# A change to a kernel

A Trainium2 kernel in raw Bass. Each change is traced through the code before it is run; then its result is given, and at the end why.

## The inputs

From the reference program:

~~~python
kernel_name = 'mk_prb_d1_jaxref_r4_5be171'
~~~

The reference program's inputs, by name, type and shape:

~~~text
L0_attn_x: float32 [8, 512, 256]
L0_attn_WQ: float32 [256, 256]
L0_attn_WK: float32 [256, 256]
L0_attn_WV: float32 [256, 256]
L0_attn_WO: float32 [256, 256]
L0_ffn_Wq: float32 [16, 256, 64]
L0_ffn_Wk: float32 [16, 256, 64]
L0_ffn_Wv: float32 [16, 8, 256, 64]
L0_ffn_Wo: float32 [16, 8, 64, 256]
L0_ffn_Wsel_v: float32 [16, 8, 256]
L0_ffn_Wsel_o: float32 [16, 8, 256]
L0_ffn_ln1_g: float32 [256]
L0_ffn_ln1_b: float32 [256]
L0_ffn_ln2_g: float32 [256]
L0_ffn_ln2_b: float32 [256]
L0_ffn_W1: float32 [256, 1024]
L0_ffn_b1: float32 [1024]
L0_ffn_W2: float32 [1024, 256]
L0_ffn_b2: float32 [256]
~~~

## The kernel

This version passes the check below. Parts that the changes do not touch are left out, as marked.

~~~python
from contextlib import ExitStack
import concourse.bass as bass
from concourse import mybir
B, S, D = 8, 512, 256
H = 16
CA = D // H
P, E = 64, 8
F = 1024
NROT = 32
HALF = NROT // 2
EPS = 1e-5
NP = 128
TT = S // NP
KC = D // NP
FC = F // NP
HP = H // 2
# ... lines 17 to 20 left out
STK = 6 * CA
STRIP = 2 * CA
BIG = 1e30
SIG_ONE = 17.4
PAIRS = B * HP
SLOTS = 8
UNITS = 2 * SLOTS
PRO, FIRST, INNER, LAST, TAIL = range(5)
# ... lines 29 to 65 left out
        return kind in (INNER, LAST, TAIL)
    if job[0] in AHEAD:
        return kind in (PRO, FIRST, INNER)
    return kind in (FIRST, INNER, LAST)
# ... lines 70 to 79 left out
def w_at(kind, it, job):
    i = W_BASE[kind] + W_JOBS[kind].index(job)
    return i % 2, it * (NW // 2) + i // 2, it * NW + i
# ... lines 83 to 88 left out
        if kind in (FIRST, INNER, LAST):
# ... lines 90 to 101 left out
def build(nc, x, wqk, wv, wo, w_out, w1, w2, b1, rows, ident, ident_h, mask, rope, rank, out):
# ... lines 103 to 111 left out
    with ExitStack() as ctx:
        def sb(name, shape, dt=f32):
            return ctx.enter_context(nc.sbuf_tensor(name, shape, dt))
        def sem(name):
            return ctx.enter_context(nc.semaphore(name))
        ident_sb = sb("ident_sb", [NP, NP])
# ... lines 118 to 121 left out
        b1_sb = sb("b1_sb", [NP, FC])
        zero_hb = sb("zero_hb", [NP, S], bf16)
        primer = sb("primer", [1, 8])
        wq_st = sb("wq_st", [NP, KC * NPROJ])
        st = sb("st", [NP, 2, 2 * S])
        wq_h = sb("wq_h", [NP, KC, NPROJ], f32r)
        wq_l = sb("wq_l", [NP, KC, NPROJ], f32r)
        wv_h = sb("wv_h", [NP, 2, KC, S], f32r)
        wv_l = sb("wv_l", [NP, 2, KC, S], f32r)
        wo_h = sb("wo_h", [NP, E, D], f32r)
        wo_l = sb("wo_l", [NP, E, D], f32r)
        xx = sb("xx", [NP, 2, 2, KC, S // 2], f32r)
# ... lines 134 to 137 left out
        go = sb("go", [NP, E, S])
# ... lines 139 to 143 left out
        q_h = sb("q_h", [NP, S], f32r)
        q_l = sb("q_l", [NP, S], f32r)
        k_h = sb("k_h", [NP, S], f32r)
        k_l = sb("k_l", [NP, S], f32r)
# ... lines 148 to 156 left out
        probs = sb("probs", [NP, 2, 2, S])
# ... lines 158 to 161 left out
        u_h = sb("u_h", [NP, 2, S], f32r)
        u_l = sb("u_l", [NP, 2, S], f32r)
        a_out = sb("a_out", [4 * STRIP, S])
# ... lines 165 to 169 left out
        best = sb("best", [NP, TT * 4])
        rest = rot[:, 0].rearrange("q t g c -> q g t c")
        pe8 = pt_e[:].rearrange("q j t s -> q (j t) s")
        pc8 = pt_c[:].rearrange("q j t s -> q (j t) s")
        def rows_view(ap):
            return ap.rearrange("q a (c n) -> q (a c) n", n=D)
        x_sb = [rows_view(pc8[:, 2 * i:2 * i + 2]) for i in range(2)]
        xn = [rows_view(pc8[:, 4 + 2 * i:6 + 2 * i]) for i in range(2)]
# ... lines 178 to 190 stand in the diff
        scale = oo[:, 1]
# ... lines 192 to 198 stand in the diff
        tbank = bank[4:6]
        wbank = bank[6:8]
        consts_in = sem("consts_in")
        zeroed = sem("zeroed")
        xa_in = [sem("xa_in0"), sem("xa_in1")]
        wq_in = sem("wq_in")
        st_in = [sem("st_in0"), sem("st_in1")]
        wsplit_step = sem("wsplit_step")
        wq_split = sem("wq_split")
        wv_split = [sem("wv_split0"), sem("wv_split1")]
        wo_split = [sem("wo_split0"), sem("wo_split1")]
        norm_step = sem("norm_step")
# ... lines 211 to 225 left out
        w_full = sem("w_full")
# ... lines 227 to 244 left out
        u_ready = sem("u_ready")
        uh_done = sem("uh_done")
        ul_done = sem("ul_done")
        o_done = sem("o_done")
        y_free = sem("y_free")
        a_stored = sem("a_stored")
        den_in = sem("den_in")
        rden_made = sem("rden_made")
        rden_out = sem("rden_out")
# ... lines 254 to 259 stand in the diff
        s1_ready = sem("s1_ready")
        acc_ready = sem("acc_ready")
        resid_ready = sem("resid_ready")
        fin_step = sem("fin_step")
        fin_ready = sem("fin_ready")
        out_stored = sem("out_stored")
        cbank = {"w0": bank[6], "w1": bank[7], "y0": bank[2], "y1": bank[3],
                 "f0": bank[4], "f1": bank[5], "z0": bank[0], "z1": bank[1]}
        def s1T_at(b):
            return max(0, 2 * b - 1)
        def wo_at(b):
            return 2 * b + 2 if b < B - 1 else 2 * b + 1
        block = ctx.enter_context(nc.Block())
        @block.sync
        def _(sp):
            for dst, src in ((ident_sb[:], ident), (ident_hb[:], ident_h), (mask_sb[:], mask), (rope_sb[:], rope),
                             (rank_sb[:], rank), (b1_sb[:], b1)):
# ... lines 277 to 279 left out
            def load_wv(p, j):
                sp.dma_start(st[:, j], wv[bass.ds(p, 1), :, j].rearrange("o q c -> (o q) c")).then_inc(st_in[j], 16)
            def load_wo(p, j):
                sp.dma_start(st[:, j], wo[bass.ds(p, 1), :, j].rearrange("o q c -> (o q) c")).then_inc(st_in[j], 16)
# ... lines 284 to 305 left out
            def load_x(b, half):
                sp.dma_start(xx.bitcast(f32)[:, half].rearrange("q l k c -> q (l k c)"), xs_d[bass.ds(b, 1), half].rearrange("o q c -> (o q) c")).then_inc(x_in[half], 16)
# ... lines 308 to 322 left out
            def v_full(kind, it, i):
                sp.wait_ge(w_full, w_at(kind, it, ("V", i))[2] + 1)
# ... lines 325 to 328 left out
            def load_scale(it):
                sp.wait_ge(rden_stored, it * 64 + 64)
                for j in range(2):
                    sp.dma_start(scale[j * P:(j + 1) * P, :], scale_d[j].rearrange("t a c -> (t a c)").unsqueeze(0).to_broadcast([P, S])).then_inc(scale_in, 16)
            def body(p, b, kind, before=None, after=None, weights=False, more=False):
                it = p * B + b
                if weights:
                    sp.wait_ge(wq_split, p + 1)
                    load_wq(p + 1)
                    for j in range(2):
                        sp.wait_ge(wo_split[j], p + 1)
                        load_wv(p + 1, j)
                if before is not None:
                    store_a(*before, kind, it)
                    sp.wait_ge(u_ready, it * E - E // 2)
# ... lines 344 to 356 left out
                if before is not None:
                    sp.wait_ge(u_ready, it * E)
# ... lines 359 to 367 left out
            def middle(p):
                with sp.Fori(1, B - 2) as b:
                    body(p, b, INNER, before=(p, b - 1), after=(p, b + 2))
            def ends(p):
                body(p, B - 2, INNER, before=(p, B - 3), after=(p + 1, 0), weights=True)
                body(p, B - 1, INNER, before=(p, B - 2), after=(p + 1, 1), more=True)
            body(0, 0, FIRST, after=(0, 2))
            middle(0)
            ends(0)
            with sp.Fori(1, HP - 1) as p:
                body(p, 0, INNER, before=(p - 1, B - 1), after=(p, 2))
                middle(p)
# ... lines 380 to 387 stand in the diff
            sp.wait_ge(v_ready, 8 * PAIRS)
            sp.dma_start(w_out_sb, w_out).then_inc(c_in, 16)
            store_a(HP - 1, B - 1, TAIL, PAIRS - 1)
# ... lines 391 to 403 stand in the diff
                        sp.dma_start((aT, aT_late)[g][:, k], a_d[b, g, k * HP // 2:(k + 1) * HP // 2, :, 0:CA, :].rearrange("p j c s -> (p j) c s")).then_inc(aT_in, 16)
                    sp.dma_start(rden_b[:, k], rden_d[b, k * HP:(k + 1) * HP].unsqueeze(1).to_broadcast([HP, CA, S])).then_inc(aT_in, 16)
            sp.wait_ge(rden_made, 1)
            sp.dma_start(rden_d.rearrange("b h s -> (b h) s"), rden_all).then_inc(rden_out, 16)
            sp.wait_ge(rden_out, 16)
            sp.wait_ge(ul_done, E * PAIRS)
            sp.wait_ge(o_done, E * PAIRS)
            load_aT(0)
            for b in range(B):
                if b + 1 < B:
                    sp.wait_ge(c_full["w1"], wo_at(b) + 1)
                    load_aT(b + 1)
                sp.wait_ge(fin_ready, b + 1)
                sp.dma_start(out_v[b], fin).then_inc(out_stored, 16)
                if b + 2 < B:
                    load = sp.dma_start(x_c[b % 2], x_v[b + 2])
                    load.then_inc(xc_in[b % 2], 16)
            sp.wait_ge(out_stored, B * 16)
        @block.gpsimd
        def _(pool):
            nc.gpsimd.memset(zero_hb[:], 0.0).then_inc(zeroed, 1)
# ... lines 425 to 428 left out
            def halves(high, low, src, zeros, step, done):
                nc.gpsimd.tensor_tensor(high, src, zeros, ALU.add).then_inc(wsplit_step, 1)
                pool.wait_ge(wsplit_step, step)
                nc.gpsimd.tensor_tensor(low, src, high.bitcast(f32), ALU.subtract).then_inc(done, 1)
            def split_wq(p):
                pool.wait_ge(wq_in, 16 * p + 16)
                halves(wq_h[:], wq_l[:], wq_st[:].rearrange("q (k n) -> q k n", k=KC),
                       zero_hb[:, None, 0:NPROJ].to_broadcast([NP, KC, NPROJ]), 5 * p + 1, wq_split)
            def split_wv(p, j):
                pool.wait_ge(st_in[j], 32 * p + 16)
                halves(wv_h[:, j], wv_l[:, j], st[:, j].rearrange("q (k n) -> q k n", k=KC),
                       zero_hb[:, None, :].to_broadcast([NP, KC, S]), 5 * p + 2 + j, wv_split[j])
            def split_wo(p, j):
                pool.wait_ge(st_in[j], 32 * p + 32)
                es = slice(j * E // 2, (j + 1) * E // 2)
# ... lines 444 to 449 stand in the diff
                    low = nc.gpsimd.tensor_tensor(x_low[b % 2][k], y_sb[:, b, k], x_high[b % 2][k].bitcast(f32), ALU.subtract)
                low.then_inc(xl_ready, 1)
            early = {0: lambda: split_wq(0), 1: lambda: split_wv(0, 0), 2: lambda: split_wv(0, 1),
                     3: lambda: split_wo(0, 0), 4: lambda: split_wo(0, 1)}
            for b in range(B):
                split_x(b)
                if b in early:
                    early[b]()
            def body(kind, it, p=None, wv_next=False, wo_now=False):
# ... lines 459 to 461 left out
                def proj_done():
                    for t in (TT - 2, TT - 1):
                        at, prior, _ = w_at(kind, it, ("P", t))
# ... lines 465 to 468 left out
                def do(job):
                    name, e = job
                    if name == "VC":
                        if kind != FIRST:
                            pool.wait_ge(w_full, w_at(kind, it, ("AT", 0))[2] + 1)
                        pool.wait_ge(v_ready, it * 8 + 8)
                        nc.gpsimd.tensor_tensor(v_sb[:].rearrange("q t j c -> q (t j c)"), v_next[:].rearrange("q t j c -> q (t j c)"), zero_hb[:], ALU.add).then_inc(vc_ready, 1)
                    elif name == "UL":
                        of = it - 1 if kind != TAIL else it
                        pool.wait_ge(uh_done, of * E + e + 1)
                        nc.gpsimd.tensor_tensor(u_l[:, e % 2], uf[:, e % 2], u_h.bitcast(f32)[:, e % 2], ALU.subtract).then_inc(ul_done, 1)
                    elif name == "RP":
# ... lines 481 to 484 left out
                        if e == 0:
                            nc.gpsimd.tensor_tensor(rot[:, 0], a, cos, ALU.mult)
                            nc.gpsimd.tensor_tensor(rot[:, 1], c, sin, ALU.mult)
                        else:
                            nc.gpsimd.tensor_tensor(rot[:, 2], a, sin, ALU.mult)
                            nc.gpsimd.tensor_tensor(rot[:, 3], c, cos, ALU.mult).then_inc(pool_step, 1)
                    elif name == "RS":
                        step(1)
                        nc.gpsimd.tensor_tensor(a, rot[:, 0], rot[:, 1], ALU.subtract)
                        nc.gpsimd.tensor_tensor(c, rot[:, 2], rot[:, 3], ALU.add).then_inc(rope_ready, 1)
                    elif name == "RA":
                        pool.wait_ge(part_high, n * 2 + 1)
                        pool.wait_ge(rope_ready, n + 1)
                        nc.gpsimd.tensor_tensor(rest, src, part[:, :, :, 0, :], ALU.subtract).then_inc(pool_step, 1)
                    elif name == "PC":
                        step(2)
                        pool.wait_ge(part_high, n * 2 + 2)
                        nc.gpsimd.tensor_tensor(part[:, :, :, 2, :], rest, part[:, :, :, 1, :], ALU.subtract).then_inc(pool_step, 1)
                for s in range(SLOTS):
                    for job in fill(kind, POOL_FILL, s):
# ... lines 505 to 510 stand in the diff
                if wo_now:
                    pool.wait_ge(o_done, it * E)
                    split_wo(p, 1)
                if wv_next:
                    for j in range(2):
                        pool.wait_ge(w_full, w_at(kind, it, ("V", 5 + 2 * j))[2] + 1)
                        split_wv(p + 1, j)
            body(PRO, 0)
            body(FIRST, 0)
            with pool.Fori(1, B - 2) as b:
                body(INNER, b)
            body(INNER, B - 2, 0, wv_next=True)
            body(INNER, B - 1)
            with pool.Fori(1, HP - 1) as p:
                body(INNER, p * B, p, wo_now=True)
                with pool.Fori(1, B - 2) as b:
                    body(INNER, p * B + b)
                body(INNER, p * B + (B - 2), p, wv_next=True)
                body(INNER, p * B + (B - 1))
            body(INNER, PAIRS - B, HP - 1, wo_now=True)
            with pool.Fori(1, B - 1) as b:
# ... lines 532 to 550 stand in the diff
            pe.wait_ge(zeroed, 3)
            def turn_in(b):
                pe.wait_ge(xn_ready, b + 1)
                for k in range(KC):
                    i = b % 2 * KC + k
                    if b > 1:
                        pe.wait_ge(a_free[i], b // 2)
                    for t in range(TT):
                        mm = nc.tensor.transpose(bank[i][:, t * NP:(t + 1) * NP], xn[b % 2][:, t, k * NP:(k + 1) * NP], ident_sb[:])
                    mm.then_inc(a_full[i], 1)
# ... lines 561 to 564 left out
            def three(out, chunks):
                n = 0
                for lh, ll, rh, rl in chunks:
                    for lhs, rhs in ((lh, rh), (lh, rl), (ll, rh)):
                        n += 1
                        last = nc.tensor.matmul(out, lhs, rhs, start=n == 1, stop=n == 3 * len(chunks))
                return last
            def scores(s, n, first=False, low_ready=lambda i: None):
# ... lines 573 to 576 left out
                if s % 2 == 0:
                    for i, (q, k) in enumerate(((q_h, k_h), (q_l, k_h), (q_h, k_l))):
                        if i > 0:
                            low_ready(i - 1)
                        for j in range(2):
                            rows_j = slice(j * P, (j + 1) * P)
                            mm = nc.tensor.matmul(sbank[j][:], q[rows_j, qs], k[rows_j, :], start=i == 0, stop=i == 2)
                            if i == 2:
                                mm.then_inc(s_full, 1)
# ... lines 586 to 589 left out
            def body(kind, it):
# ... lines 591 to 601 left out
                def turn(s):
                    for j in range(2):
                        o = t_bank(j, ("turn", s))
                        pe.wait_ge(exp_done, it * UNITS + 2 * s + j + 1)
                        for c in range(TT if s % 2 == 0 else s // 2 + 1):
                            mm = nc.tensor.transpose(o[:, c * NP:(c + 1) * NP], probs[:, s % 2, j, c * NP:(c + 1) * NP], ident_sb[:])
# ... lines 608 to 623 left out
                def turn_heads(i):
                    o = w_bank(("QK", i))
                    pe.wait_ge(rope_ready, n + 1)
                    for t in range(TT):
                        mm = nc.tensor.transpose(o[:, t * NP:(t + 1) * NP], raw[:, t, i * NP:(i + 1) * NP], ident_sb[:])
                    mm.then_inc(w_full, 1)
                def turn_stack(i):
                    o = t_bank(i, ("ST", i))
                    pe.wait_ge(stack_ready, n + 1)
                    for g in range(2):
                        for t in range(TT):
                            mm = nc.tensor.transpose(o.bitcast(bf16)[0:STK, (g * TT + t) * NP:(g * TT + t + 1) * NP],
# ... lines 636 to 643 left out
                def attend():
# ... lines 645 to 647 left out
                    for k in range(TT):
                        for j in range(2):
                            mm = nc.tensor.matmul(o[j * P:(j + 1) * P, :], v_sb[:, k, j, :], pt_e[:, j, k, :], start=k == 0, stop=k == TT - 1)
                    mm.then_inc(w_full, 1)
                def attend_causal():
# ... lines 653 to 655 left out
                    for ks in ((0, 1), (3, 2)):
                        for g, k in enumerate(ks):
                            for j in range(2):
                                c = slice((2 * g + j) * STRIP, (2 * g + j + 1) * STRIP)
                                mm = nc.tensor.matmul(o[c, k * NP:S], va[:, k, j, :], pt_c[:, j, k, k * NP:S], start=k < 2, stop=k > 1, skip_group_check=True)
                    mm.then_inc(w_full, 1)
                def mix(e):
# ... lines 663 to 668 left out
                    for i in range(KC):
                        c = slice(i * NP, (i + 1) * NP)
                        for k, (w, u) in enumerate(((wo_h, u_h), (wo_h, u_l), (wo_l, u_h))):
                            mm = nc.tensor.matmul(ybank[i][:], w[:, e, c], u[:, e % 2], start=e == 0 and k == 0, stop=e == E - 1 and k == 2,
                                                  skip_group_check=True)
# ... lines 674 to 696 left out
                def stack_turned():
                    for i in range(2):
                        if kind == FIRST:
                            pe.wait_ge(t_free[i], t_at(PRO, 0, i, ("ST", i)) + 1)
                        elif kind == INNER or kind == LAST:
                            pe.wait_ge(t_free[i], t_at(INNER, it, i, ("ST", i)) + 1 - NT[i])
# ... lines 703 to 724 left out
            pe.wait_ge(y_free, PAIRS + 1)
            pe.wait_ge(exp_done, PAIRS * UNITS)
            for i in range(2):
                at, prior, _ = w_at(TAIL, PAIRS - 1, (("AT", "AC")[i], 0))
                pe.wait_ge(w_free[at], prior + 1)
            for i in range(2):
                pe.wait_ge(t_free[i], t_at(LAST, PAIRS - 1, i, ("turn", 7)) + 1)
            def c_bank(name, at):
                if at > 0:
                    pe.wait_ge(c_free[name], at)
                return cbank[name]
            def turn_y(b):
                for i in range(2):
                    o = c_bank(f"y{i}", b)
                    for t in (2 * i, 2 * i + 1):
                        for k in range(KC):
                            mm = nc.tensor.transpose(o[:, (t % 2) * D + k * NP:(t % 2) * D + (k + 1) * NP], y_sb[:, b, k, t * NP:(t + 1) * NP], ident_sb[:])
                    mm.then_inc(c_full[f"y{i}"], 1)
            def turn_s1(b):
                pe.wait_ge(s1_ready, b + 1)
# ... lines 745 to 760 stand in the diff
                    for t in (2 * i, 2 * i + 1):
                        for k in range(chunks):
                            mm = nc.tensor.matmul(o[:, (t % 2) * D:(t % 2 + 1) * D], lhs[:, k, t * NP:(t + 1) * NP], w[:, k, :], start=k == 0, stop=k == chunks - 1)
# ... lines 764 to 782 stand in the diff
            nc.scalar.activation(primer[:, 0:1], ident_sb[0:1, 0:1], ACT.Copy).then_inc(a_stored, 16)
            def roots(n):
                act.wait_ge(var_ready, n + 1)
                nc.scalar.activation(root[:], var[:], ACT.Sqrt).then_inc(root_ready, 1)
            def turned_in(b):
                if b > 1:
                    act.wait_ge(xs_out[b % 2], 64 * (b // 2))
                for k in range(KC):
                    i = b % 2 * KC + k
                    act.wait_ge(a_full[i], b // 2 + 1)
                    nc.scalar.activation(y_sb[:, b, k, :], bank[i][:], ACT.Copy).then_inc(a_step, 1)
                    act.wait_ge(a_step, KC * b + k + 1)
                    nc.scalar.activation(x_high[b % 2][k], bank[i][:], ACT.Copy).then_inc(a_free[i], 1)
                    act.wait_ge(a_free[i], b // 2 + 1)
                    nc.scalar.activation(primer[:, 1:2], ident_sb[0:1, 0:1], ACT.Copy).then_inc(xh_ready, 1)
            for b in range(B):
                roots(b)
                turned_in(b)
            def exps(s, n):
                qt, w = s // 2, S if s % 2 == 0 else (s // 2 + 1) * NP
                for j in range(2):
                    act.wait_ge(nmax_ready, n * UNITS + 2 * s + j + 1)
                    kw = {"accum_out": den[:, qt, j:j + 1]} if s % 2 == 0 else {}
                    nc.scalar.activation(probs[:, s % 2, j, 0:w], sbank[j][:, 0:w], ACT.Exp, bias=nmax[:, 2 * s + j:2 * s + j + 1], **kw).then_inc(exp_done, 1)
            def body(kind, it):
# ... lines 808 to 814 left out
                def turned(s):
# ... lines 816 to 818 left out
                    for j in range(2):
                        act.wait_ge(t_full[j], t_at(kind, it, j, ("turn", s)) + 1)
                        nc.scalar.activation(dst[:, j, 0:m, qt * NP:(qt + 1) * NP], tbank[j][:, 0:m * NP].rearrange("q (c m) -> q c m", m=NP),
                                             ACT.Copy).then_inc(t_free[j], 1)
                def w_filled(job):
                    at, prior, total = w_at(kind, it, job)
                    act.wait_ge(w_full, total + 1)
                    return wbank[at], w_free[at]
                def do(job):
                    name, i = job
                    if name == "P":
# ... lines 830 to 833 left out
                        nc.scalar.activation(raw[:, i, :], o[:, 0:NPROJ], ACT.Copy).then_inc(free, 1)
# ... lines 835 to 846 left out
                    elif name == "PB":
                        act.wait_ge(pool_step, n * 3 + 2)
                        nc.scalar.activation(part[:, :, :, 1, :], rest, ACT.Copy).then_inc(part_high, 1)
                    elif name == "VN":
                        if kind != PRO:
                            act.wait_ge(va_ready, n)
                        nc.scalar.activation(va_next[:].rearrange("q t j c -> q t (j c)"), raw[:, :, NQK + 4 * CA:NQK + NA], ACT.Copy).then_inc(va_next_ready, 1)
                    elif name == "VA":
                        if kind != FIRST:
                            act.wait_ge(w_full, w_at(kind, it, ("AC", 0))[2] + 1)
                        act.wait_ge(va_next_ready, it + 1)
                        nc.scalar.activation(va[:, :, :, 0:CA], va_next[:], ACT.Copy).then_inc(va_ready, 1)
# ... lines 859 to 864 left out
                    elif name == "SK":
                        nc.scalar.activation(sk[:, :, 0:3, :], pk, ACT.Copy)
                        nc.scalar.activation(sk[:, :, 3:5, :], pk[:, :, 0:2, :], ACT.Copy)
                        nc.scalar.activation(sk[:, :, 5, :], pk[:, :, 0, :], ACT.Copy).then_inc(stack_ready, 1)
                    elif name == "QH":
                        o, _ = w_filled(("QK", i))
                        nc.scalar.activation((q_h, k_h)[i][:], o[:], ACT.Copy, scale=(P ** -0.5, 1.0)[i]).then_inc(qk_high, 1)
                    elif name == "SO":
                        act.wait_ge(t_full[i], t_at(kind, it, i, ("ST", i)) + 1)
                        nc.scalar.activation(stackT[:, 2 * i:2 * i + 2, :], tbank[i].bitcast(bf16)[0:STK, :].rearrange("q (g s) -> q g s", g=2),
                                             ACT.Copy, scale=(CA ** -0.5, 1.0)[i]).then_inc(t_free[i], 1)
                    elif name == "AC":
                        o, free = w_filled(job)
                        act.wait_ge(a_stored, 32 * of + 16)
                        nc.scalar.activation(a_out[:], o[:], ACT.Copy).then_inc(free, 1)
                    else:
                        act.wait_ge(u_ready, of * E + i + 1)
                        act.wait_ge(o_done, of * E + i - 1) if kind == TAIL or i > 1 else None
                        nc.scalar.activation(u_h[:, i % 2], uf[:, i % 2], ACT.Copy).then_inc(uh_done, 1)
# ... lines 884 to 889 left out
                for s in range(SLOTS):
                    if s < SLOTS - 1:
                        exps(s + 1, it)
                    elif kind != LAST:
                        exps(0, n)
                    for job in fill(kind, ACT_FILL, s):
                        do(job)
                    turned(s)
            body(PRO, 0)
            body(FIRST, 0)
            with act.Fori(1, PAIRS - 1) as it:
                body(INNER, it)
            body(LAST, PAIRS - 1)
            body(TAIL, PAIRS - 1)
# ... lines 904 to 923 stand in the diff
            dve.wait_ge(zeroed, 3)
            nc.vector.memset(primer[:, 2:3], 0.0).then_inc(y_free, 1)
            nc.vector.memset(rden[:], 0.0)
            nb = 0
            def made(ins):
                nonlocal nb
                nb += 1
                ins.then_inc(norm_step, 1)
                dve.wait_ge(norm_step, nb)
            def normalize(dst, src, n):
                for t in range(TT):
                    last = nc.vector.bn_stats(stats[:, t, :], src(t))
                made(last)
                for t in range(TT):
                    last = nc.vector.bn_aggr(mv[:, t, :], stats[:, t, :])
                made(last)
                nc.vector.tensor_scalar(var[:], mv[:, :, 1], EPS, None, ALU.add).then_inc(var_ready, 1)
                dve.wait_ge(root_ready, n + 1)
                made(nc.vector.reciprocal(rstd[:], root[:]))
                made(nc.vector.tensor_tensor(root[:], var[:], rstd[:], ALU.mult))
                made(nc.vector.tensor_tensor(root[:], root[:], rstd[:], ALU.mult))
                made(nc.vector.tensor_scalar(root[:], root[:], -0.5, 1.5, ALU.mult, ALU.add))
                made(nc.vector.tensor_tensor(rstd[:], rstd[:], root[:], ALU.mult))
                for t in range(TT):
                    last = nc.vector.tensor_scalar(dst[:, t, :], src(t), mv[:, t, 0:1], rstd[:, t:t + 1], ALU.subtract, ALU.mult)
                return last
            def norm_in(b):
                dve.wait_ge(xa_in[b % 2], 16 * (b // 2) + 16)
                if b > 1:
                    dve.wait_ge(a_full[b % 2 * KC + 1], b // 2)
                normalize(xn[b % 2], lambda t: x_sb[b % 2][:, t, :], b).then_inc(xn_ready, 1)
# ... lines 955 to 963 left out
            def body(kind, it):
                n = it + 1 if kind != PRO else 0
                of = it if kind == TAIL else it - 1
                def w_filled(job):
                    at, prior, total = w_at(kind, it, job)
                    dve.wait_ge(w_full, total + 1)
                    return wbank[at], w_free[at], prior + 1
                def v_gate(i):
# ... lines 972 to 978 left out
                    nc.vector.tensor_tensor(m, o[:].rearrange("q (c e) -> q c e", e=E), g, ALU.mult).then_inc(free, 1)
# ... lines 980 to 1020 left out
                def do(job):
# ... lines 1022 to 1026 left out
                    elif name == "QL":
                        o, free, _ = w_filled(("QK", i))
                        dve.wait_ge(qk_high, 2 * n + i + 1)
                        if i == 0:
                            last = nc.vector.scalar_tensor_tensor(q_l[:], o[:], P ** -0.5, q_h.bitcast(f32)[:], ALU.mult, ALU.subtract)
                        else:
                            last = nc.vector.tensor_tensor(k_l[:], o[:], k_h.bitcast(f32)[:], ALU.subtract)
                        last.then_inc(free, 1)
# ... lines 1035 to 1041 left out
                    elif name == "ON":
                        o, free, count = w_filled(("AT", 0))
                        dve.wait_ge(scale_in, 32 * of + 32)
                        nc.vector.tensor_tensor(oo[:, 0], o[:], scale, ALU.mult).then_inc(free, 1)
                        dve.wait_ge(free, count)
                    elif name == "U":
                        if i % 4 == 0:
                            dve.wait_ge(go_in[i // 4], 32 * of + 32)
                        if i > 1 or kind == TAIL:
                            dve.wait_ge(ul_done, of * E + i - 1)
                        nc.vector.tensor_tensor(uf[:, i % 2], oo[:, 0], go[:, i], ALU.mult).then_inc(u_ready, 1)
                    else:
                        dve.wait_ge(o_done, of * E + E)
                        b = (it + 7) & 7 if kind == INNER else of % B
                        for k in range(KC):
                            y = y_sb[:, bass.ds(b, 1), k, :].rearrange("q o s -> q (o s)")
                            last = nc.vector.tensor_tensor(y, ybank[k][:], y, ALU.add)
                        last.then_inc(y_free, 1)
# ... lines 1060 to 1065 left out
                for s in range(SLOTS):
                    if s < SLOTS - 1:
                        row_max(s + 1, it)
                    elif kind != LAST:
# ... lines 1070 to 1072 left out
            body(PRO, 0)
            body(FIRST, 0)
            with dve.Fori(1, PAIRS - 1) as it:
                body(INNER, it)
            body(LAST, PAIRS - 1)
            body(TAIL, PAIRS - 1)
            def row(i):
                return rows_sb[:, i:i + 1, :].to_broadcast([NP, TT, D])
# ... lines 1081 to 1125 stand in the diff
    import concourse.bacc as bacc
    from concourse import mybir as mb
    from concourse.bass_utils import run_bass_kernel_spmd
    a = {k: np.asarray(v) for k, v in inputs.items()}
    def chunks(w):
        return np.ascontiguousarray(w.reshape(-1, NP, w.shape[1]).transpose(1, 0, 2))
    f = "L0_ffn_"
    cols = []
    for h in range(0, H, 2):
        cols.append(np.concatenate(
            [a[f + "Wq"][h], a[f + "Wq"][h + 1], a[f + "Wk"][h], a[f + "Wk"][h + 1]]
            + [a["L0_attn_" + w][:, h * CA:(h + 2) * CA] for w in ("WQ", "WK", "WV")]
            + [a[f + w][h:h + 2].reshape(2 * E, D).T for w in ("Wsel_v", "Wsel_o")], axis=1))
    wqk = np.stack([chunks(c).reshape(NP, KC * NPROJ) for c in cols])
    wv = a[f + "Wv"].reshape(HP, 2, E, KC, NP, P).transpose(0, 4, 1, 3, 5, 2).reshape(HP, NP, 2, KC * P * E)
    wo = a[f + "Wo"].reshape(HP, 2, E, P, D).transpose(0, 1, 3, 2, 4).reshape(HP, NP, 2, E // 2 * D)
    rows = np.stack([a[f + n] for n in ("ln1_g", "ln1_b", "ln2_g", "ln2_b", "b2")])
    rows = np.ascontiguousarray(np.broadcast_to(rows, (NP, 5, D)))
# ... lines 1144 to 1162 left out
~~~

## The check

Each version is built for the chip and then run in the instruction-level simulator with its race detector on. The run must end, and the outputs must be finite and agree with the reference within bounds. A version can fail by a data race, a semaphore race, a deadlock, NaN or inf, wrong values, a read of memory that it has not written, or a refusal by the build. The simulator fills memory that was never written with NaN and refuses most reads of bytes that still belong to an earlier tile.

## Change 1, to the kernel above

~~~diff
--- before.py
+++ after.py
@@ -178,13 +178,19 @@
         x_high = [(q_h[:], k_h[:]), (u_h[:, 0], u_h[:, 1])]
         x_low = [(q_l[:], k_l[:]), (u_l[:, 0], u_l[:, 1])]
         level, one, two, odds = (vm[:, i // 2, i % 2 * (S // 2):i % 2 * (S // 2) + TT * NG].rearrange("q (t n) -> q t n", t=TT) for i in range(4))
-        w1_sb = go[:, 0:4].rearrange("q (k a) s -> q k (a s)", k=KC)
-        w2_sb = go[:, 4:8].rearrange("q a (c n) -> q (a c) n", n=D)
-        hT = pe8
+        w1_h, w1_l = (w[:].rearrange("q j k s -> q j (k s)") for w in (wv_h, wv_l))
+        w2_h, w2_l = wo_h, wo_l
+        w2_rows = st[:].rearrange("q j (e d) -> q (j e) d", d=D)
+        HT = 4
+        hT_h = xx[:].rearrange("q l m k c -> q (l m k c)").rearrange("q (f s) -> q f s", f=HT)
+        hT_l = [q_h, q_l, k_h, k_l]
+        hT = [go[:, 2], go[:, 3]]
+        zT = go[:, 0:KC]
         x_c = x_sb
-        s1 = [rows_view(probs[:, 0]), rows_view(pc8[:, 4:6])]
-        s1T = probs[:, 1]
-        acc = rows_view(pc8[:, 6:8])
+        s1 = [rows_view(probs[:, 0]), rows_view(pc8[:, 4:6]), rows_view(probs[:, 1])]
+        s1T_h, s1T_l = u_h, u_l
+        acc = [rows_view(pc8[:, 6:8]), rows_view(go[:, 4:6])]
+        den_all, rden_all = go[:, 6:8], a_out[:]
         aT = uf
         aT_late = rot[:].rearrange("q a t g c -> q (a t g c)").rearrange("q (k s) -> q k s", k=KC)
         rden_b = oo
@@ -192,7 +198,6 @@
         rows_sb = raw[:].rearrange("q t n -> q (t n)")[:, 0:5 * D].rearrange("q (r n) -> q r n", n=D)
         w_out_sb = vm[:, 0].rearrange("q (k n) -> q k n", k=KC)
         fin = st[:, 0].rearrange("q (t n) -> q t n", t=TT)
-        den_all, rden_all = st[:, 1].rearrange("q (g s) -> q g s", g=2), st[:, 0, 0:S]
         bank = [ctx.enter_context(nc.psum_tensor(f"bank{i}", [NP, S], f32)) for i in range(8)]
         ybank = bank[0:2]
         sbank = bank[2:4]
@@ -254,6 +259,13 @@
         c_in = sem("c_in")
         xc_in = [sem("xc_in0"), sem("xc_in1")]
         aT_in = sem("aT_in")
+        w1_in = sem("w1_in")
+        w2_in = sem("w2_in")
+        w1_split = sem("w1_split")
+        w2_split = sem("w2_split")
+        s1T_high = sem("s1T_high")
+        hT_low = sem("hT_low")
+        f_done = sem("f_done")
         aT_ready = sem("aT_ready")
         c_full = {n: sem("c_full_" + n) for n in ("w0", "w1", "y0", "y1", "f0", "f1", "z0", "z1")}
         c_free = {n: sem("c_free_" + n) for n in ("w0", "w1", "y0", "y1", "f0", "f1", "z0", "z1")}
@@ -380,8 +392,13 @@
                 ends(p)
             body(HP - 1, 0, INNER, before=(HP - 2, B - 1), after=(HP - 1, 2))
             middle(HP - 1)
+            for j in range(2):
+                sp.wait_ge(wo_split[j], HP)
+            sp.dma_start(st[:], w1).then_inc(w1_in, 16)
             body(HP - 1, B - 2, INNER, before=(HP - 1, B - 3))
             body(HP - 1, B - 1, LAST, before=(HP - 1, B - 2))
+            sp.wait_ge(w1_split, 2)
+            sp.dma_start(st[:], w2.rearrange("q e d -> q (e d)").rearrange("q (j n) -> q j n", j=2)).then_inc(w2_in, 16)
             sp.wait_ge(stack_ready, PAIRS)
             sp.wait_ge(qk_high, 2 * PAIRS)
             sp.dma_start(rows_sb, rows).then_inc(c_in, 16)
@@ -391,13 +408,9 @@
             for b in range(2):
                 sp.dma_start(x_c[b], x_v[b]).then_inc(xc_in[b], 16)
             sp.wait_ge(a_stored, 32 * PAIRS + 16)
-            for j in range(2):
-                sp.wait_ge(wo_split[j], HP)
+            sp.wait_ge(u_ready, E * PAIRS)
             for g in range(2):
                 sp.dma_start(den_all[:, g], a_d[:, g, :, :, CA, :].rearrange("b p j s -> b (p j) s")).then_inc(den_in, 16)
-            sp.wait_ge(u_ready, E * PAIRS)
-            sp.dma_start(w1_sb, w1).then_inc(c_in, 16)
-            sp.dma_start(w2_sb, w2).then_inc(c_in, 16)
             def load_aT(b):
                 for k in range(KC):
                     for g in range(2):
@@ -444,6 +457,17 @@
                 halves(wo_h[:, es].rearrange("q (a e) d -> q a (e d)", a=2), wo_l[:, es].rearrange("q (a e) d -> q a (e d)", a=2),
                        st[:, j].rearrange("q (a n) -> q a n", a=2),
                        zero_hb[:, None, :].to_broadcast([NP, 2, S]), 5 * p + 4 + j, wo_split[j])
+            def split_w1(j):
+                pool.wait_ge(w1_in, 16)
+                pool.wait_ge(w_full, w_at(INNER, PAIRS - 2, ("V", 7))[2] + 1)
+                halves(w1_h[:, j].rearrange("q (k n) -> q k n", k=2), w1_l[:, j].rearrange("q (k n) -> q k n", k=2), st[:, j].rearrange("q (k n) -> q k n", k=2),
+                       zero_hb[:, None, :].to_broadcast([NP, 2, S]), 5 * HP + 1 + j, w1_split)
+            def split_w2(j):
+                pool.wait_ge(w2_in, 16)
+                pool.wait_ge(o_done, E * PAIRS)
+                fs = slice(j * FC // 2, (j + 1) * FC // 2)
+                halves(w2_h[:, fs].rearrange("q (a e) d -> q a (e d)", a=2), w2_l[:, fs].rearrange("q (a e) d -> q a (e d)", a=2),
+                       w2_rows[:, fs].rearrange("q (a e) d -> q a (e d)", a=2), zero_hb[:, None, :].to_broadcast([NP, 2, S]), 5 * HP + 3 + j, w2_split)
             def split_x(b):
                 for k in range(KC):
                     pool.wait_ge(xh_ready, KC * b + k + 1)
@@ -505,6 +529,8 @@
                         do(job)
                     if wv_next and s == SLOTS - 2:
                         split_wq(p + 1)
+                    if kind == LAST and s in (SLOTS - 4, SLOTS - 2):
+                        split_w1((s - SLOTS + 4) // 2)
                     if wo_now and s == SLOTS - 2:
                         pool.wait_ge(o_done, (it - 1) * E + E // 2)
                         split_wo(p, 0)
@@ -532,19 +558,30 @@
                 body(INNER, b + (PAIRS - B))
             body(LAST, PAIRS - 1)
             body(TAIL, PAIRS - 1)
-            pool.wait_ge(c_in, 64)
-            for b in range(B):
+            for j in range(2):
+                split_w2(j)
+            pool.wait_ge(c_in, 32)
+            def low_of_hidden(b, f):
+                pool.wait_ge(c_free[f"f{f % 2}"], b * (FC // 2) + f // 2 + 1)
+                nc.gpsimd.tensor_tensor(hT_l[f % HT][:], hT[f % 2], hT_h.bitcast(f32)[:, f % HT, :], ALU.subtract).then_inc(hT_low, 1)
+            def finish(b):
                 pool.wait_ge(acc_ready, b + 1)
-                nc.gpsimd.tensor_tensor(acc, acc, rows_sb[:, 2:3, :].to_broadcast([NP, TT, D]), ALU.mult).then_inc(fin_step, 1)
+                nc.gpsimd.tensor_tensor(acc[b % 2], acc[b % 2], rows_sb[:, 2:3, :].to_broadcast([NP, TT, D]), ALU.mult).then_inc(fin_step, 1)
                 pool.wait_ge(fin_step, 2 * b + 1)
-                nc.gpsimd.tensor_tensor(acc, acc, rows_sb[:, 3:4, :].to_broadcast([NP, TT, D]), ALU.add).then_inc(fin_step, 1)
+                nc.gpsimd.tensor_tensor(acc[b % 2], acc[b % 2], rows_sb[:, 3:4, :].to_broadcast([NP, TT, D]), ALU.add).then_inc(fin_step, 1)
                 pool.wait_ge(fin_step, 2 * b + 2)
                 pool.wait_ge(resid_ready, b + 1)
                 if b > 0:
                     pool.wait_ge(out_stored, 16 * b)
                 else:
                     pool.wait_ge(rden_out, 16)
-                nc.gpsimd.tensor_tensor(fin, acc, x_c[b % 2], ALU.add).then_inc(fin_ready, 1)
+                nc.gpsimd.tensor_tensor(fin, acc[b % 2], x_c[b % 2], ALU.add).then_inc(fin_ready, 1)
+            for b in range(B):
+                for f in range(FC):
+                    low_of_hidden(b, f)
+                if b > 0:
+                    finish(b - 1)
+            finish(B - 1)
         @block.tensor
         def _(pe):
             pe.wait_ge(consts_in, 6 * 16)
@@ -745,16 +782,33 @@
                 for k in range(KC):
                     o = c_bank(f"w{k}", s1T_at(b))
                     for t in range(TT):
-                        mm = nc.tensor.transpose(o[:, t * NP:(t + 1) * NP], s1[b % 2][:, t, k * NP:(k + 1) * NP], ident_sb[:])
+                        mm = nc.tensor.transpose(o[:, t * NP:(t + 1) * NP], s1[b % 3][:, t, k * NP:(k + 1) * NP], ident_sb[:])
                     mm.then_inc(c_full[f"w{k}"], 1)
             def hidden(b, f):
                 if f == 0:
                     for k in range(KC):
                         pe.wait_ge(c_free[f"w{k}"], s1T_at(b) + 1)
                 o = c_bank(f"f{f % 2}", b * (FC // 2) + f // 2)
-                for k in range(KC):
-                    mm = nc.tensor.matmul(o[:], w1_sb[:, k, f * NP:(f + 1) * NP], s1T[:, k, :], start=k == 0, stop=k == KC - 1)
-                mm.then_inc(c_full[f"f{f % 2}"], 1)
+                c = slice(f * NP, (f + 1) * NP)
+                three(o[:], [(w1_h[:, k, c], w1_l[:, k, c], s1T_h[:, k, :], s1T_l[:, k, :]) for k in range(KC)]).then_inc(c_full[f"f{f % 2}"], 1)
+            def ffn_out(b, f):
+                if f == 0:
+                    for i in range(2):
+                        c_bank(f"z{i}", 2 * b)
+                pe.wait_ge(hT_low, b * FC + f + 1)
+                for i in range(2):
+                    c = slice(i * NP, (i + 1) * NP)
+                    for n, (w, h) in enumerate(((w2_h, hT_h[:, f % HT]), (w2_l, hT_h[:, f % HT]), (w2_h, hT_l[f % HT][:]))):
+                        mm = nc.tensor.matmul(cbank[f"z{i}"][:], w[:, f, c], h, start=f == 0 and n == 0, stop=f == FC - 1 and n == 2, skip_group_check=True)
+                mm.then_inc(f_done, 1)
+            def turn_z(b):
+                for i in range(2):
+                    pe.wait_ge(c_free[f"z{i}"], 2 * b + 1)
+                for i in range(2):
+                    for t in (2 * i, 2 * i + 1):
+                        for k in range(KC):
+                            mm = nc.tensor.transpose(cbank[f"z{i}"][:, (t % 2) * D + k * NP:(t % 2) * D + (k + 1) * NP], zT[:, k, t * NP:(t + 1) * NP], ident_sb[:])
+                    mm.then_inc(c_full[f"z{i}"], 1)
             def rows_of(name, at, lhs, w, chunks):
                 for i in range(2):
                     o = c_bank(f"{name}{i}", at)
@@ -764,19 +818,27 @@
                     mm.then_inc(c_full[f"{name}{i}"], 1)
             turn_y(0)
             turn_s1(0)
-            pe.wait_ge(c_in, 64)
+            pe.wait_ge(w1_split, 2)
             for b in range(B):
-                if b + 1 < B:
-                    turn_y(b + 1)
                 for f in range(FC):
                     hidden(b, f)
+                    if f == 0 and b > 0:
+                        turn_z(b - 1)
+                    if f == 1 and b + 1 < B:
+                        turn_y(b + 1)
+                    if f > 1:
+                        if b == 0 and f == 2:
+                            pe.wait_ge(w2_split, 2)
+                        ffn_out(b, f - 2)
                 if b + 1 < B:
                     turn_s1(b + 1)
-                for i in range(2):
-                    pe.wait_ge(c_free[f"f{i}"], (b + 1) * (FC // 2))
-                rows_of("z", b, hT, w2_sb, FC)
+                ffn_out(b, FC - 2)
+                if b == 0:
+                    pe.wait_ge(c_in, 32)
                 pe.wait_ge(aT_ready, b + 1)
                 rows_of("w", wo_at(b), aT, w_out_sb, KC)
+                ffn_out(b, FC - 1)
+            turn_z(B - 1)
         @block.scalar
         def _(act):
             act.wait_ge(consts_in, 6 * 16)
@@ -904,20 +966,31 @@
             def s1_out(b):
                 for k in range(KC):
                     act.wait_ge(c_full[f"w{k}"], s1T_at(b) + 1)
-                    nc.scalar.activation(s1T[:, k, :], cbank[f"w{k}"][:], ACT.Copy).then_inc(c_free[f"w{k}"], 1)
-            roots(B)
+                    nc.scalar.activation(s1T_h[:, k, :], cbank[f"w{k}"][:], ACT.Copy).then_inc(s1T_high, 1)
+            n_root = B
+            roots(n_root)
             s1_out(0)
             for b in range(B):
                 for f in range(FC):
-                    if f == FC // 2 and b + 1 < B:
-                        roots(B + 2 * b + 1)
-                    if f == 0 and b > 0:
-                        act.wait_ge(c_full["z1"], b)
+                    if f == 2 and b + 1 < B:
+                        n_root += 1
+                        roots(n_root)
                     act.wait_ge(c_full[f"f{f % 2}"], b * (FC // 2) + f // 2 + 1)
-                    nc.scalar.activation(hT[:, f, :], cbank[f"f{f % 2}"][:], ACT.Relu, bias=b1_sb[:, f:f + 1]).then_inc(c_free[f"f{f % 2}"], 1)
+                    if b > 0 or f >= HT:
+                        act.wait_ge(f_done, b * FC + f - HT + 1)
+                    nc.scalar.activation(hT_h[:, f % HT, :], cbank[f"f{f % 2}"][:], ACT.Relu, bias=b1_sb[:, f:f + 1])
+                    if b > 0 or f > 1:
+                        act.wait_ge(hT_low, b * FC + f - 1)
+                    nc.scalar.activation(hT[f % 2], cbank[f"f{f % 2}"][:], ACT.Relu, bias=b1_sb[:, f:f + 1]).then_inc(c_free[f"f{f % 2}"], 1)
                 if b + 1 < B:
                     s1_out(b + 1)
-                roots(B + 2 * b + (2 if b + 1 < B else 1))
+                if b > 0:
+                    n_root += 1
+                    roots(n_root)
+                act.wait_ge(f_done, b * FC + FC)
+                for k in range(KC):
+                    nc.scalar.activation(zT[:, k, :], cbank[f"z{k}"][:], ACT.Copy).then_inc(c_free[f"z{k}"], 1)
+            roots(n_root + 1)
         @block.vector
         def _(dve):
             dve.wait_ge(consts_in, 6 * 16)
@@ -1081,45 +1154,64 @@
             def first_norm(b, n):
                 for i in range(2):
                     dve.wait_ge(c_full[f"y{i}"], b + 1)
-                if b > 1:
-                    dve.wait_ge(acc_ready, b - 1)
-                last = normalize(s1[b % 2], lambda t: cbank[f"y{t // 2}"][:, (t % 2) * D:(t % 2 + 1) * D], n)
+                last = normalize(s1[b % 3], lambda t: cbank[f"y{t // 2}"][:, (t % 2) * D:(t % 2 + 1) * D], n)
                 made(last)
                 for i in range(2):
                     nc.vector.memset(primer[:, 3 + i:4 + i], 0.0).then_inc(c_free[f"y{i}"], 1)
-                made(nc.vector.tensor_tensor(s1[b % 2], s1[b % 2], row(0), ALU.mult))
-                nc.vector.tensor_tensor(s1[b % 2], s1[b % 2], row(1), ALU.add).then_inc(s1_ready, 1)
+                made(nc.vector.tensor_tensor(s1[b % 3], s1[b % 3], row(0), ALU.mult))
+                nc.vector.tensor_tensor(s1[b % 3], s1[b % 3], row(1), ALU.add).then_inc(s1_ready, 1)
+            def low_of_s1(b):
+                for k in range(KC):
+                    dve.wait_ge(s1T_high, KC * b + k + 1)
+                    nc.vector.tensor_tensor(s1T_l[:, k, :], cbank[f"w{k}"][:], s1T_h.bitcast(f32)[:, k, :], ALU.subtract).then_inc(c_free[f"w{k}"], 1)
             def with_bias(b):
                 dve.wait_ge(s1_ready, b + 1)
                 for k in range(KC):
                     dve.wait_ge(c_full[f"w{k}"], s1T_at(b) + 1)
-                made(nc.vector.tensor_tensor(s1[b % 2], s1[b % 2], row(4), ALU.add))
+                made(nc.vector.tensor_tensor(s1[b % 3], s1[b % 3], row(4), ALU.add))
+            def scale_aT(b):
+                dve.wait_ge(aT_in, 96 * b + 96)
+                made(nc.vector.tensor_tensor(aT[:, :, NP:S], aT[:, :, NP:S], aT_late[:, :, NP:S], ALU.add))
+                nc.vector.tensor_tensor(aT[:], aT[:], rden_b[:], ALU.mult).then_inc(aT_ready, 1)
+            def add_ffn(b):
+                if b > 1:
+                    dve.wait_ge(fin_ready, b - 1)
+                for i in range(2):
+                    dve.wait_ge(c_full[f"z{i}"], b + 1)
+                    made(nc.vector.tensor_tensor(acc[b % 2][:, 2 * i:2 * i + 2, :], cbank[f"z{i}"][:].rearrange("q (t d) -> q t d", t=2), s1[b % 3][:, 2 * i:2 * i + 2, :], ALU.add))
+                    nc.vector.memset(primer[:, 5:6], 0.0).then_inc(c_free[f"z{i}"], 1)
+            def second_norm(b, n):
+                normalize(acc[b % 2], lambda t: acc[b % 2][:, t, :], n).then_inc(acc_ready, 1)
+            def resid(b):
+                dve.wait_ge(xc_in[b % 2], 16 * (b // 2) + 16)
+                for i in range(2):
+                    dve.wait_ge(c_full[f"w{i}"], wo_at(b) + 1)
+                    nc.vector.tensor_tensor(x_c[b % 2][:, 2 * i:2 * i + 2, :], cbank[f"w{i}"][:].rearrange("q (t d) -> q t d", t=2), x_c[b % 2][:, 2 * i:2 * i + 2, :], ALU.add).then_inc(c_free[f"w{i}"], 1)
+                dve.wait_ge(c_free["w1"], wo_at(b) + 1)
+                nc.vector.memset(primer[:, 6:7], 0.0).then_inc(resid_ready, 1)
             dve.wait_ge(c_in, 32)
             dve.wait_ge(den_in, 32)
             made(nc.vector.tensor_tensor(den_all[:, 0, NP:S], den_all[:, 0, NP:S], den_all[:, 1, NP:S], ALU.add))
             nc.vector.reciprocal(rden_all, den_all[:, 0]).then_inc(rden_made, 1)
-            first_norm(0, B)
+            n_norm = B
+            first_norm(0, n_norm)
+            low_of_s1(0)
             for b in range(B):
+                if b > 0:
+                    add_ffn(b - 1)
                 if b + 1 < B:
-                    first_norm(b + 1, B + 2 * b + 1)
+                    n_norm += 1
+                    first_norm(b + 1, n_norm)
                 with_bias(b)
-                dve.wait_ge(aT_in, 96 * b + 96)
-                made(nc.vector.tensor_tensor(aT[:, :, NP:S], aT[:, :, NP:S], aT_late[:, :, NP:S], ALU.add))
-                nc.vector.tensor_tensor(aT[:], aT[:], rden_b[:], ALU.mult).then_inc(aT_ready, 1)
+                scale_aT(b)
+                if b + 1 < B:
+                    low_of_s1(b + 1)
                 if b > 0:
-                    dve.wait_ge(fin_ready, b)
-                for i in range(2):
-                    dve.wait_ge(c_full[f"z{i}"], b + 1)
-                    made(nc.vector.tensor_tensor(acc[:, 2 * i:2 * i + 2, :], cbank[f"z{i}"][:].rearrange("q (t d) -> q t d", t=2), s1[b % 2][:, 2 * i:2 * i + 2, :], ALU.add))
-                    nc.vector.memset(primer[:, 5:6], 0.0).then_inc(c_free[f"z{i}"], 1)
-                normalize(acc, lambda t: acc[:, t, :], B + 2 * b + (2 if b + 1 < B else 1)).then_inc(acc_ready, 1)
-                dve.wait_ge(xc_in[b % 2], 16 * (b // 2) + 16)
-                for i in range(2):
-                    dve.wait_ge(c_full[f"w{i}"], wo_at(b) + 1)
-                    last = nc.vector.tensor_tensor(x_c[b % 2][:, 2 * i:2 * i + 2, :], cbank[f"w{i}"][:].rearrange("q (t d) -> q t d", t=2), x_c[b % 2][:, 2 * i:2 * i + 2, :], ALU.add)
-                    last.then_inc(c_free[f"w{i}"], 1)
-                dve.wait_ge(c_free["w1"], wo_at(b) + 1)
-                nc.vector.memset(primer[:, 6:7], 0.0).then_inc(resid_ready, 1)
+                    n_norm += 1
+                    second_norm(b - 1, n_norm)
+                resid(b)
+            add_ffn(B - 1)
+            second_norm(B - 1, n_norm + 1)
 def kernel(**inputs):
     import ml_dtypes
     import numpy as np
~~~

### Trace

1. The diff in order.
   - Aliases: w1_h/w1_l on wv_h/wv_l, w2_h/w2_l on wo_h/wo_l, hT_h on xx, hT_l on q_h, q_l, k_h, k_l, and hT, zT, acc[1], den_all on go. s1 gains probs[:, 1], s1T_h/s1T_l sit on u_h/u_l, and rden_all on a_out.
   - Seven new semaphores.
   - SP: w1 then w2 are loaded into st; the wo_split wait moves earlier; c_in ends at 32.
   - Pool: split_w1, split_w2, low_of_hidden, and finish one batch late.
   - PE: three-term hidden, ffn_out into the z banks, turn_z.
   - ACT: s1T_high, two Relus per f, zT copies, new root numbering.
   - DVE: low_of_s1, and add_ffn and second_norm one batch late.

2. Shapes. st is [128, 2, 1024], 2048 words, and w1 filled a [128, 2, 1024] view before. wv_h as "q j (k s)" is [128, 2, 1024]. w2 is [128, 8, 256]; its two-step view is [128, 2, 1024], and w2_rows gives eight rows of 256, matching wo_h. xx has 2·2·2·256 = 2048 words, four rows of 512. a_out has 4·STRIP = 128 partitions by 512. Every view fits, and f32r reads on Pool and DVE go through bitcast(f32).

3. Can the w1 load overwrite st while a wo half is unread? `sp.wait_ge(wo_split[j], HP)` for both j precedes it, and that increment sits on the low half's subtract, the last reader. Pool issues split_wo(7, 1) at iteration 56, well before SP's body for 62, so the wait can be met. The w2 load follows `sp.wait_ge(w1_split, 2)`.

4. Are wv_h/wv_l still in use at split_w1? It waits for V7 of iteration 62. The passing wv_next code waits for V5 and V7 of iteration p*B+6 before replacing that pair's weights, so V runs one iteration ahead and 62 is the last user. In LAST, s = 4 gives j = 0 and s = 6 gives j = 1. wsplit_step stands at 5·8 = 40; the steps are 41, 42 (w1), then 43, 44 (w2). split_w2 waits `o_done, E * PAIRS`, which retires the last mix. Interior lines of some job bodies are left out.

5. First touches of the other reused bytes.
   - go: ACT's TAIL U jobs wait u_ready up to 512, after DVE's last read, so hT and zT are free. SP waits `u_ready, E * PAIRS` before loading den_all. DVE itself last read the acc[1] part.
   - a_out: den_in is raised by DMAs issued after `a_stored, 32 * PAIRS + 16`, so the reciprocal into a_out comes after its last store.
   - u_h/u_l: s1_out waits c_full["w0"], raised by PE after its mixes; DVE then waits s1T_high.
   - xx, q and k: ACT and Pool write them only behind a finished hidden, later on PE than the projections and scores. TensorE matmuls complete in program order, as the Trainium skill says of the tensor engine, so those completions cover the earlier reads.

6. The hidden ring, b = 0. At f = 4 ACT waits f_done >= 1, so ffn_out(0,0) has read hT_h[0] and hT_l[0]. At f = 2 it waits hT_low >= 1, so go[:, 2] has been subtracted. At b = 1, f = 0 the waits are f_done >= 5, hT_low >= 7: ffn_out(0,4) and low(0,6), the previous users of ring slot 0 and parity 0. At b = 7, f = 7: 60 and 62, again four and two back. Pool's write of hT_l[f%4] inherits the f_done wait through c_free.

7. The first Relu carries no increment. Can Pool read hT_h too early? Pool waits for c_free on the second Relu, on the same engine. The Trainium skill's PSUM page calls ScalarE's queue strict FIFO and ties engine updates to completion, so the second Relu's increment follows the first. The SK job hands over three copies with one increment in the same way.

8. w banks. Uses run turn_s1(0), turn_s1(1), wo(0), turn_s1(2), wo(1), ... with indices 0, 1, 2, 3, 4, and wo(7) at 15. Frees now come only from DVE: low_of_s1 and resid. For turn_s1(2), c_free >= 3 needs low 0, low 1, resid 0, and DVE does these in that order. wo(7) needs 15: eight lows plus resids 0 to 6. ACT and DVE both read a w bank, but DVE waits s1T_high for that k.

9. z banks. c_free z has two incrementers; can a wait be met by the wrong one? ffn_out(b,0) waits 2b, ACT's zT copy raises 2b+1 after f_done 8b+8, turn_z waits 2b+1, and add_ffn raises 2b+2 only after c_full z. They strictly alternate, so no wrong match. In `ffn_out` the start flag occurs once per bank per batch, at f = 0, n = 0. turn_z(b-1) is issued after hidden(b,0) and before ffn_out(b,0). zT is rewritten only after f_done at the batch end, which follows turn_z(b-1) on PE.

10. Root numbering. DVE: 8, 9 for first_norm 0 and 1; at b = 1, 10 then 11; at b = 6, 20 then 21; at b = 7, 22; last 23. ACT: 8; b = 0 at f = 2 gives 9; b = 1 gives 10 and 11; b = 7 gives 22; last 23. Both agree.

11. Could a cycle form at b = 1? ACT at f = 2 needs first_norm(2). DVE must first pass low_of_s1(1), resid(0) and add_ffn(0). resid(0) needs rows_of at b = 0, whose aT_ready and c_free >= 2 come from DVE earlier. add_ffn(0) needs turn_z(0), which needs zT from ACT's end of b = 0. turn_y(2) follows hidden(1,1), needing only c_free f1 = 4. So DVE reaches first_norm(2) and ACT resumes. At batch end ACT does s1_out(2), then root 11; DVE does low_of_s1(2), then second_norm(0): the same order. Pool's finish(0) comes after all its lows, so ffn_out(1,7) does not wait on it.

12. SP and the last batch. aT for b = 2 is loaded after fin_ready 1, raised in Pool's b = 1, and DVE needs it in b = 2. For b = 7, SP's load follows fin_ready 6, raised in Pool's b = 6. add_ffn(7) waits fin_ready 6, guarding acc[1]. PE's final turn_z(7) needs c_free z = 15, ACT's last zT copy.

13. Removed waits. The `acc_ready, b - 1` wait in first_norm guarded Pool's use of the single acc; fin_ready in add_ffn now guards the pair. s1[b % 3] was last read by add_ffn(b-3), earlier on DVE, and PE's turn_s1 read is covered in with_bias. c_in 64 becomes 32 because w1 and w2 have their own semaphores. fin over st follows w2_split, reached through acc_ready.

14. Arithmetic: high/low products drop only low×low; turn_z restores token rows, t by k, as add_ffn reads them; b2 enters through with_bias. No fault was found. The riskiest access is ACT overwriting hT_h on xx, closed by `act.wait_ge(f_done, b * FC + f - HT + 1)`. The forecast is a pass, with residual doubt from the omitted lines.

Verdict before the run: it passes the check (chance of passing: 85 in 100).

### Result

The version passed the check.

## Why change 1 passed

A near version failed with a data race:

~~~text
RaceCondition: Single-core race (core 0)
READ(probs) without proper synchronization with prior op WRITE(probs) which is DVE instruction #4493, but this READ is only synchronized with DVE instructions through #4492.
Prior Instruction I-6745 : DVE TensorTensor wait:S[c_full_w1]>=6 out=[dt.float32@probs_set:[[2048, 128], [1, 1024]]] in=[dt.float32@probs_set:[[2048, 128], [1, 1024]], dt.float32@raw_set+1024:[[1536, 128], [0, 4], [1, 256]]] op=AluOpType.add  update:S[norm_step]++1
[cut]
~~~

From that version to this one:

~~~diff
--- before.py
+++ after.py
@@ -783,5 +783,5 @@
                     o = c_bank(f"w{k}", s1T_at(b))
                     for t in range(TT):
-                        mm = nc.tensor.transpose(o[:, t * NP:(t + 1) * NP], s1[b % 2][:, t, k * NP:(k + 1) * NP], ident_sb[:])
+                        mm = nc.tensor.transpose(o[:, t * NP:(t + 1) * NP], s1[b % 3][:, t, k * NP:(k + 1) * NP], ident_sb[:])
                     mm.then_inc(c_full[f"w{k}"], 1)
             def hidden(b, f):
~~~

The place that the near version broke is the three-slot rotation of `s1`: `first_norm`, `with_bias`, `add_ffn` and PE's `turn_s1` must all pick the same slot. Here `turn_s1` transposes `s1[b % 3]` after `pe.wait_ge(s1_ready, b + 1)`, so it reads what `first_norm(b)` wrote. `with_bias(b)` changes that slot only after `c_full` reaches `s1T_at(b) + 1`, which the transposes raise.

The near version read `s1[b % 2]`. Its message names a DVE add waiting `c_full_w1` >= 6, with `raw_set+1024`, which is `row(4)`: `with_bias(3)`, since s1T_at(3) + 1 = 6. It writes the first 1024 words of probs, slot 3 % 3 = 0. The reader is cut off; it is likely `turn_s1(4)`, where 4 % 2 = 0. That waits `s1_ready` >= 5, raised by the last instruction of `first_norm(4)`, which DVE issues just before `with_bias(3)`. This fits "only synchronized with DVE instructions through #4492" against a write at #4493.

With `b % 3`, `turn_s1(4)` reads slot 1, and `with_bias(4)` waits for 8. The deciding rule comes from the code and the message: a semaphore covers a reader only for writes up to the instruction that raised it, so a later write to the slot it reads is not covered.

On a chip. No chip run of this version is shown, and a pass in the simulator leaves that open.

The trace in hindsight. The forecast was right. Step 13 decided it: slot reuse lies behind `add_ffn(b-3)` on DVE, and the transposes are covered in `with_bias`. It did not compare the indices of `turn_s1` and its writers, the spot the near version broke, and step 14 named hT_h as the riskiest access instead.
Step 13 is false in saying the removed wait "guarded Pool's use of the single acc": `acc_ready, b - 1` guarded reuse of the two-slot `s1`; the old `fin_ready, b` wait guarded acc.
Step 11 is false in "needing only c_free f1 = 4": `turn_y(2)` also waits for `c_free` of y0 and y1 to reach 2.
Steps 4 and 5 lean on left-out W tables and job bodies; the pass settles those doubts in the simulator.

To carry over. When a buffer goes from two rotating slots to three, check that every reader and writer on every engine uses the new modulus, and that each wait covers the writer of that very slot.
